# Pre-layernorm ReLU graph convolution with degree division and residual add

A Trainium2 kernel in raw Bass, and a series of changes to it. Each change is traced through the code, then its result is given.

The kernel first normalises `x` in 16 units of four row groups. VectorE takes the statistics and a Newton-refined inverse root, ScalarE normalises (VectorE does the first group of each unit) and rectifies, and the PE transposes each pair and multiplies it by `w_sb`; the scaled hidden rows are kept in `h_parts` as an fp16 value and an fp16 remainder. It then walks 64 row tiles of `adj` in four chunks each: SP loads a chunk into `adj_in`, VectorE makes a byte `mask`, sums it into `counts` and transposes it into one of eight `maskT` slots, and the PE multiplies each slot by `h_parts` into one of two `ps_y` banks. ScalarE and VectorE add the value and remainder halves into `acc`, GpSimd (VectorE for the last two tiles) removes the scale, and the column counts give the degrees through a small matmul into `ps_m`. `x` is loaded again in 16 batches, most of them near the end, into `x_wait` and into buffers that have become free, and each finished batch is stored. Counting semaphores order the engines and the DMAs against each other, including the reuse of `early`, `mask`, `adj_in` and `maskT`, whose slots 5 to 7 also serve as `hs`.

## The reference

~~~python
import numpy as np
import jax
import jax.numpy as jnp
def _softmax(x, axis=-1):
    return jax.nn.softmax(x, axis=axis)
def _gelu(x):
    return jax.nn.gelu(x, approximate=True)
def _silu(x):
    return jax.nn.silu(x)
def _sigmoid(x):
    return jax.nn.sigmoid(x)
def _layernorm(x, axis=-1, eps=1e-05):
    m = jnp.mean(x, axis=axis, keepdims=True)
    v = jnp.var(x, axis=axis, keepdims=True)
    return (x - m) / jnp.sqrt(v + eps)
def _scatter_add(tgt, idx, src, axis=0):
    return tgt.at[idx].add(src)
def _segment_sum(src, seg, n):
    return jax.ops.segment_sum(src, seg, n)
kernel_name = 'mk_adj_preln_d1_adj_r2_ccc0b9'
def setup_inputs(seed: int=0):
    np.random.seed(seed)
    _w = jnp.asarray
    def _rec_inputs():
        import jax
        import jax.numpy as jnp
        _gk = jax.random.key(seed)
        x = -0.0002928 + 1 * jax.random.normal(jax.random.fold_in(_gk, 1), (8192, 256), jnp.float32)
        _a = jax.random.bernoulli(jax.random.fold_in(_gk, 2), 0.00195312, (8192, 8192))
        _a = jnp.logical_or(_a, jnp.eye(8192, dtype=bool))
        _af = _a.astype(jnp.float32)
        adj = _af
        return (x, adj)
    x, adj = _rec_inputs()
    def _L0_gnn_setup():
        import jax, jax.numpy as jnp
        import numpy as np
        N = 4096
        F_IN = 256
        F_OUT = 256
        DENSITY = 0.01
        key = jax.random.key(seed)
        k_x, k_adj, k_w, k_b = jax.random.split(key, 4)
        input_features = jax.random.normal(k_x, (N, F_IN), dtype=jnp.float32)
        adj = (jax.random.uniform(k_adj, (N, N)) < DENSITY).astype(jnp.float32)
        idx = jnp.arange(N)
        adj = adj.at[idx, idx].set(1.0)
        W = jax.random.normal(k_w, (F_IN, F_OUT), dtype=jnp.float32) / np.sqrt(F_IN)
        b = jax.random.normal(k_b, (F_OUT,), dtype=jnp.float32) * 0.01
        return {'input_features': input_features, 'adj': adj, 'W': W, 'b': b}
    _L0_gnn_all = _L0_gnn_setup()
    _L0_gnn_in = {k: v for k, v in _L0_gnn_all.items() if k in ('W', 'b')}
    del _L0_gnn_all
    return {'x': x, 'adj': adj, 'L0_gnn_W': _L0_gnn_in['W'], 'L0_gnn_b': _L0_gnn_in['b']}
def reference(x, adj, L0_gnn_W, L0_gnn_b):
    import jax
    import jax.numpy as jnp
    def _L0_gnn_ref(input_features, adj, W, b):
        import jax, jax.numpy as jnp
        import numpy as np
        N = 4096
        F_IN = 256
        F_OUT = 256
        DENSITY = 0.01
        A = (adj != 0).astype(input_features.dtype)
        hidden = input_features @ W + b
        deg = jnp.sum(A, axis=0)
        return A @ hidden / deg[:, None]
    h = jnp.maximum(_layernorm(x, axis=-1), 0.0)
    x = x + _L0_gnn_ref(h, adj, L0_gnn_W, L0_gnn_b)
    return x
_drawn_inputs = setup_inputs
def setup_inputs(seed=0):
    import zlib
    import numpy as np
    out = dict(_drawn_inputs(seed))
    spreads = {}
    factors = {'L0_gnn_b': 6.034}
    for name, (base, spread) in spreads.items():
        noise = np.random.default_rng([zlib.crc32(name.encode()), seed]).standard_normal(out[name].shape)
        drawn = base * np.exp(spread * noise) if base else spread * noise
        out[name] = jnp.asarray(drawn.astype(out[name].dtype))
    for name, factor in factors.items():
        out[name] = (out[name] * factor).astype(out[name].dtype)
    return out
~~~

## The kernel

This version passes the check below.

~~~python
from contextlib import ExitStack
import numpy as np
import concourse.bass as bass
from concourse import mybir
FP32 = mybir.dt.float32
FP16 = mybir.dt.float16
FP8 = mybir.dt.float8e5
I32 = mybir.dt.int32
U32 = mybir.dt.uint32
U16 = mybir.dt.uint16
U8 = mybir.dt.uint8
ALU = mybir.AluOpType
ACT = mybir.ActivationFunctionType
AX = mybir.AxisListType
P = 128
QUADS = 4
QP = P // QUADS
MASK_INT = 4
MASK_FP8 = 2.0 ** -14
LN_EPS = 1e-5
FP16_TOP = 2.0 ** 14
def gnn_kernel(nc, x, adj, w, b, out):
    N, F = x.shape
    TILES = N // P
    QUARTER = N // QUADS
    CHUNKS = 4
    RUN = QUARTER // CHUNKS
    BLOCKS = RUN // P
    LANES = 4
    GROUPS = N // P
    CG = GROUPS // CHUNKS
    PAIRS = GROUPS // 2
    CP = PAIRS // CHUNKS
    FH = F // P
    SLOTS = 2 * CHUNKS
    BODIES = TILES // 2
    SEG = 4
    SEGS = BODIES // SEG
    assert (2 * SEG + 1) * 4 * MASK_INT < 256
    XB = 4
    BATCHES = TILES // XB
    ADJ_X = 2 * CHUNKS
    UNITS = GROUPS // LANES
    LOADS = [(0, 1), (1, 1), (2, 2), (4, 4), (8, 4), (12, 4)]
    assert LOADS[-1][0] + LOADS[-1][1] == UNITS and LANES == 4
    ctx = ExitStack()
    with ctx:
        def sb(name, shape, dt):
            return ctx.enter_context(nc.sbuf_tensor(name, shape, dt))
        def pb(name):
            return ctx.enter_context(nc.psum_tensor(name, [P, 512], FP32))
        def sem(name):
            return ctx.enter_context(nc.semaphore(name))
        h_parts = sb("h_parts", [P, GROUPS, 2 * F], FP16)
        acc = sb("acc", [P, TILES * F], FP32)
        xs = acc[:, :].rearrange("p (g f) -> p g f", f=F)
        adj_in = sb("adj_in", [P, CHUNKS, 4 * RUN], FP32)
        mask = sb("mask", [P, 2, 4 * RUN], U8)
        maskT = sb("maskT", [P, SLOTS, 4 * RUN], FP8)
        counts = sb("counts", [P, CHUNKS, RUN], U8)
        halves = sb("halves", [P, 2 * RUN], U8)
        fours = sb("fours", [P, RUN], U8)
        x_wait = sb("x_wait", [P, XB * F], FP32)
        early = sb("early", [P, 2 * XB * F], FP32)
        rel = early[:, 0:4 * F].rearrange("p (u g f) -> p u g f", u=2, g=2)
        w_sb = early[:, 4 * F:4 * F + FH * F].rearrange("p (h f) -> p h f", h=FH)
        b_all = early[:, 6 * F:7 * F]
        ident = early[:, 7 * F:7 * F + P]
        ones = early[:, 7 * F + P:7 * F + 2 * P]
        assert FH == 2 and 2 * P == F
        col_sum = sb("col_sum", [P, QUARTER], FP16)
        hs = maskT[:, SLOTS - 3:SLOTS, :].bitcast(FP32)
        low = sb("low", [P, 2, F], FP32)
        b_col = sb("b_col", [P, FH], FP32)
        w_top = sb("w_top", [P, FH], FP32)
        bound = sb("bound", [P, FH], FP32)
        pow2 = sb("pow2", [P, FH], FP32)
        scale = sb("scale", [P, FH], FP32)
        unscale_all = sb("unscale_all", [P, F], FP32)
        diag = low[:, :, :].rearrange("p i (h m) -> p i h m", h=FH)
        quad = sb("quad", [P, QUADS], FP16)
        stats = sb("stats", [P, 2 * LANES, 6], FP32)
        mv = sb("mv", [P, GROUPS, 2], FP32)
        veps = sb("veps", [P, GROUPS], FP32)
        rvar = sb("rvar", [P, GROUPS], FP32)
        root = sb("root", [P, GROUPS], FP32)
        newt = sb("newt", [P, 3, LANES], FP32)
        rstd = sb("rstd", [P, GROUPS], FP32)
        shift = sb("shift", [P, GROUPS], FP32)
        rdeg = sb("rdeg", [P, TILES], FP32)
        deg_q = sb("deg_q", [P, TILES], FP32)
        ps_x = [pb("ps_x0"), pb("ps_x1")]
        ps_h = [pb("ps_h0"), pb("ps_h1")]
        ps_y = [pb("ps_y0"), pb("ps_y1")]
        ps_m = pb("ps_m")
        s_adj = [sem(f"adj_loaded{c}") for c in range(CHUNKS)]
        s_x = [sem(f"x_loaded{n}") for n in range(len(LOADS))]
        s_w = sem("w_loaded")
        s_bias = sem("bias_loaded")
        s_const = sem("constants_made")
        s_ident = sem("ident_zeroed")
        s_wT = sem("w_transposed")
        s_scale_step = sem("scale_step")
        s_bcast = sem("scales_broadcast")
        s_ws = sem("weights_scaled")
        s_ln = sem("layernorm_step")
        s_rvar = sem("inverse_variance_ready")
        s_root = sem("root_ready")
        s_rstd = sem("rstd_ready")
        s_stats = sem("unit_statistics")
        s_xn0 = sem("first_group_normalized")
        s_xn = sem("pair_normalized")
        s_xT = sem("pair_transposed")
        s_relu = sem("pair_relu_done")
        s_hid = sem("pair_hidden_in_psum")
        s_hs = sem("pair_hidden_in_sbuf")
        s_hi = sem("pair_value_written")
        s_lo = sem("pair_remainder_written")
        s_mask = sem("mask_made")
        s_maskT = sem("mask_transposed")
        s_halves = sem("half_sums")
        s_fours = sem("sums_over_c")
        s_count = sem("counts_added")
        s_zero = sem("counts_zeroed")
        s_used = sem("maskT_used")
        s_low = sem("low_copied")
        s_acc = sem("tile_added")
        s_unscaled = sem("tile_unscaled")
        s_sums = sem("column_sums_flushed")
        s_deg = sem("degrees_in_psum")
        s_rdeg = sem("degree_step")
        s_xl = [sem(f"x_again{n}") for n in range(BATCHES)]
        s_fin = sem("batch_final")
        s_scaled4 = sem("fourth_tile_scaled")
        s_fin4 = sem("fourth_tile_final")
        s_out = sem("out_stored")
        block = ctx.enter_context(nc.Block())
        adj_v = adj.rearrange("(t c r) (q k n) -> q k r t c n", c=4, r=QP, q=QUADS, k=CHUNKS)
        x_v = x.rearrange("(q b w l) f -> q w b (l f)", q=QUADS, w=QP, l=LANES)
        xs_v = acc[:, :].rearrange("p (b n) -> p b n", n=LANES * F)
        x_rows = x.rearrange("(t p) f -> p t f", p=P)
        out_rows = out.rearrange("(t p) f -> p t f", p=P)
        def x_again(n):
            if n < ADJ_X:
                at = adj_in[:, n // 2, :][:, (n % 2) * XB * F:(n % 2 + 1) * XB * F]
            elif n < ADJ_X + 2:
                at = early[:, (n - ADJ_X) * XB * F:(n - ADJ_X + 1) * XB * F]
            elif n == ADJ_X + 2:
                at = x_wait[:, :]
            elif n == ADJ_X + 3:
                at = mask[:, :, :].bitcast(FP32).rearrange("p k n -> p (k n)")
            elif n < ADJ_X + 6:
                at = maskT[:, 2 * (n - ADJ_X - 4):2 * (n - ADJ_X - 4) + 2, :].bitcast(FP32)\
                    .rearrange("p k n -> p (k n)")
            else:
                return x_again(n - ADJ_X - 6)
            return at.rearrange("p (t f) -> p t f", f=F)
        def stationary(slot, blk, lane):
            return maskT[:, slot, :].rearrange("p (b m l) -> p b m l", b=BLOCKS, l=LANES)[:, blk, :, lane]
        @block.sync
        def _(sp):
            def load_adj(tile, chunk):
                for q in range(QUADS):
                    sp.dma_start(adj_in[QP * q:QP * q + QP, chunk, :].rearrange("r (c n) -> r c n", c=4),
                                 adj_v[q, chunk, :, bass.ds(tile, 1), :, :].rearrange("r t c n -> r (t c) n"))\
                      .then_inc(s_adj[chunk], 16)
            for n, (b0, nb) in enumerate(LOADS):
                for q in range(QUADS):
                    sp.dma_start(xs_v[QP * q:QP * q + QP, b0:b0 + nb, :],
                                 x_v[q, :, b0:b0 + nb, :]).then_inc(s_x[n], 16)
                if n >= 3:
                    load_adj(0, n - 3)
            load_adj(0, CHUNKS - 1)
            def load_tiles(first, end):
                with sp.Fori(first, end) as tile:
                    for k in range(CHUNKS):
                        sp.wait_ge(s_mask, tile * CHUNKS + (k + 1 - CHUNKS))
                        load_adj(tile, k)
            def load_x(n):
                sp.dma_start(x_again(n), x_rows[:, XB * n:XB * (n + 1), :]).then_inc(s_xl[n], 16)
            load_tiles(1, 4 * SEG)
            sp.wait_ge(s_hs, PAIRS)
            for n in range(ADJ_X, ADJ_X + 3):
                load_x(n)
            load_tiles(4 * SEG, TILES)
            for n in range(ADJ_X):
                if n % 2 == 0:
                    sp.wait_ge(s_mask, (TILES - 1) * CHUNKS + n // 2 + 1)
                load_x(n)
            sp.wait_ge(s_maskT, TILES * CHUNKS)
            load_x(ADJ_X + 3)
            late = {2: (2, ADJ_X + 4), 6: (4, ADJ_X + 5)}
            for n in range(BATCHES):
                sp.wait_ge(s_fin, n + 1)
                if n < BATCHES - 1:
                    sp.wait_ge(s_fin4, n + 1)
                end = XB * (n + 1) if n < BATCHES - 1 else TILES - 1
                sp.dma_start(out_rows[:, XB * n:end, :], xs[:, XB * n:end, :]).then_inc(s_out, 16)
                if n + ADJ_X + 6 < BATCHES:
                    load_x(n + ADJ_X + 6)
                if n in late:
                    used, batch = late[n]
                    sp.wait_ge(s_used, (TILES - 2) * CHUNKS + used)
                    load_x(batch)
            sp.wait_ge(s_fin, BATCHES + 1)
            sp.dma_start(out_rows[:, TILES - 1:TILES, :], xs[:, TILES - 1:TILES, :]).then_inc(s_out, 16)
            sp.wait_ge(s_out, 16 * (BATCHES + 1))
        @block.gpsimd
        def _(pool):
            nc.gpsimd.memset(ident, 0.0).then_inc(s_ident, 1)
            pool.wait_ge(s_ident, 1)
            nc.gpsimd.affine_select(out=ident, in_=ident, compare_op=ALU.not_equal, fill=1.0,
                                    base=0, pattern=[[-1, P]], channel_multiplier=1).then_inc(s_const, 1)
            nc.gpsimd.memset(ones, 1.0).then_inc(s_const, 1)
            nc.gpsimd.memset(counts[:, :, :].bitcast(U32), 0)
            nc.gpsimd.memset(col_sum[:, :], 0.0).then_inc(s_zero, 1)
            def remainder(u):
                pool.wait_ge(s_hi, u + 1)
                nc.gpsimd.tensor_tensor(h_parts[:, 2 * u:2 * u + 2, F:2 * F],
                                        hs[:, u % 3, :].rearrange("p (g f) -> p g f", g=2),
                                        h_parts[:, 2 * u:2 * u + 2, 0:F], ALU.subtract).then_inc(s_lo, 1)
            for u in range(PAIRS):
                remainder(u)
            with pool.Fori(0, TILES - 2) as tile:
                pool.wait_ge(s_acc, tile + 1)
                nc.gpsimd.tensor_tensor(acc[:, bass.ds(tile * F, F)], acc[:, bass.ds(tile * F, F)],
                                        unscale_all[:, :], ALU.mult).then_inc(s_unscaled, 1)
            for n in range(BATCHES - 1):
                tile = XB * n + XB - 1
                pool.wait_ge(s_xl[n], 16)
                pool.wait_ge(s_scaled4, n + 1)
                nc.gpsimd.tensor_tensor(xs[:, tile, :], xs[:, tile, :], x_again(n)[:, XB - 1, :],
                                        ALU.add).then_inc(s_fin4, 1)
        @block.scalar
        def _(act):
            act.dma_start(w_sb, w.rearrange("(h p) f -> p h f", p=P)).then_inc(s_w, 16)
            act.dma_start(b_all, b.rearrange("(o f) -> o f", o=1).broadcast_to([P, F]))\
               .then_inc(s_bias, 16)
            act.dma_start(b_col[:, :], b.rearrange("(h p) -> p h", p=P),
                          allow_slow_non_contiguous=True).then_inc(s_bias, 16)
            def take_root(m):
                act.wait_ge(s_rvar, m + 1)
                nc.scalar.activation(root[:, LANES * m:LANES * (m + 1)], rvar[:, LANES * m:LANES * (m + 1)],
                                     ACT.Sqrt).then_inc(s_root, 1)
            def normalize(u):
                if u % 2 == 0:
                    act.wait_ge(s_rstd, u // 2 + 1)
                for g in (2 * u, 2 * u + 1):
                    if g % LANES:
                        last = nc.scalar.activation(xs[:, g, :], xs[:, g, :], ACT.Identity,
                                                    bias=shift[:, g:g + 1], scale=rstd[:, g:g + 1])
                last.then_inc(s_xn, 1)
            def rectify(u):
                act.wait_ge(s_xT, u + 1)
                if u >= 2:
                    act.wait_ge(s_hid, u - 1)
                nc.scalar.activation(rel[:, u % 2, :, :], ps_x[u % 2][:, :].rearrange("p (g f) -> p g f", g=2),
                                     ACT.Relu).then_inc(s_relu, 1)
            def value(u):
                act.wait_ge(s_hs, u + 1)
                nc.scalar.activation(h_parts[:, 2 * u:2 * u + 2, 0:F],
                                     hs[:, u % 3, :].rearrange("p (g f) -> p g f", g=2),
                                     ACT.Copy).then_inc(s_hi, 1)
            take_root(0)
            normalize(0)
            normalize(1)
            take_root(1)
            act.wait_ge(s_bcast, 1)
            assert FP16_TOP * MASK_FP8 == 1.0
            nc.scalar.activation(unscale_all[:, :], ps_m[:, F:2 * F], ACT.Copy)
            for m in range(UNITS):
                rectify(2 * m)
                if m + 1 < UNITS:
                    normalize(2 * m + 2)
                if m > 0:
                    value(2 * m - 1)
                rectify(2 * m + 1)
                if m + 2 < UNITS:
                    take_root(m + 2)
                if m + 1 < UNITS:
                    normalize(2 * m + 3)
                value(2 * m)
            value(PAIRS - 1)
            def copy_low(tile, bank, first):
                act.wait_ge(s_used, tile * CHUNKS + CHUNKS)
                if not first:
                    act.wait_ge(s_acc, tile - 1)
                nc.scalar.activation(low[:, bank, :], ps_y[bank][:, F:2 * F], ACT.Copy).then_inc(s_low, 1)
            for bank in range(2):
                copy_low(bank, bank, True)
            with act.Fori(1, BODIES - 1) as body:
                for bank in range(2):
                    copy_low(body * 2 + bank, bank, False)
            act.wait_ge(s_rdeg, 2)
            for n in range(BATCHES - 1):
                if n == (BATCHES - 1) // 2:
                    copy_low(TILES - 2, 0, False)
                tile = XB * n + XB - 1
                act.wait_ge(s_unscaled, tile + 1)
                nc.scalar.activation(xs[:, tile, :], xs[:, tile, :], ACT.Copy,
                                     scale=rdeg[:, tile:tile + 1]).then_inc(s_scaled4, 1)
            copy_low(TILES - 1, 1, False)
        @block.vector
        def _(dve):
            nc.vector.memset(quad[:, :], 0.0).then_inc(s_scale_step, 1)
            dve.wait_ge(s_scale_step, 1)
            for q in range(QUADS):
                nc.vector.memset(quad[QP * q:QP * (q + 1), q:q + 1], 1.0)
            scale_steps = [1]
            def scale_step(ins):
                scale_steps[0] += 1
                ins.then_inc(s_scale_step, 1)
            def scale_wait():
                dve.wait_ge(s_scale_step, scale_steps[0])
            def diagonal(i, h):
                return nc.vector.tensor_scalar(diag[:, i, h, :], ident, (scale, pow2)[i][:, h:h + 1], None, ALU.mult)
            def scale_weights():
                dve.wait_ge(s_bcast, 1)
                for h in range(FH):
                    last = nc.vector.tensor_tensor(w_sb[:, h, :], w_sb[:, h, :], ps_m[:, 0:F], ALU.mult)
                last.then_inc(s_ws, 1)
            def scale_bias():
                nc.vector.tensor_tensor(b_all, b_all, ps_m[:, 0:F], ALU.mult)
            ln_steps = [0]
            def ln_step(ins):
                ln_steps[0] += 1
                ins.then_inc(s_ln, 1)
            def ln_wait():
                dve.wait_ge(s_ln, ln_steps[0])
            def statistics(m, i):
                if i == 0:
                    for n, (m0, _) in enumerate(LOADS):
                        if m == m0:
                            dve.wait_ge(s_x[n], 16 * QUADS)
                ins = nc.vector.bn_stats(stats[:, LANES * (m % 2) + i, :], xs[:, LANES * m + i, :])
                if i == LANES - 1:
                    ins.then_inc(s_stats, 1)
            def aggregate(m):
                dve.wait_ge(s_stats, m + 1)
                for i in range(LANES):
                    last = nc.vector.bn_aggr(mv[:, LANES * m + i, :], stats[:, LANES * (m % 2) + i, :])
                ln_step(last)
            def rows(t, m):
                return t[:, LANES * m:LANES * (m + 1)]
            def add_eps(m):
                ln_wait()
                ln_step(nc.vector.tensor_scalar(rows(veps, m), mv[:, LANES * m:LANES * (m + 1), 1], LN_EPS, None,
                                                ALU.add))
            def invert(m):
                ln_wait()
                nc.vector.reciprocal(rows(rvar, m), rows(veps, m)).then_inc(s_rvar, 1)
            def newton_square(m):
                dve.wait_ge(s_root, m + 1)
                ln_step(nc.vector.tensor_tensor(newt[:, 0, :], rows(root, m), rows(root, m), ALU.mult))
            def newton_times(m):
                ln_wait()
                ln_step(nc.vector.tensor_tensor(newt[:, 1, :], newt[:, 0, :], rows(veps, m), ALU.mult))
            def newton_factor(m):
                ln_wait()
                ln_step(nc.vector.tensor_scalar(newt[:, 2, :], newt[:, 1, :], -0.5, 1.5, ALU.mult, ALU.add))
            def newton_end(m):
                ln_wait()
                ln_step(nc.vector.tensor_tensor(rows(rstd, m), rows(root, m), newt[:, 2, :], ALU.mult))
            def shift_by(m):
                ln_wait()
                nc.vector.scalar_tensor_tensor(out=rows(shift, m), in0=mv[:, LANES * m:LANES * (m + 1), 0],
                                               scalar=-1.0, in1=rows(rstd, m),
                                               op0=ALU.mult, op1=ALU.mult).then_inc(s_rstd, 1)
            def normalize_first(m):
                g = LANES * m
                nc.vector.tensor_scalar(xs[:, g, :], xs[:, g, :], mv[:, g, 0:1], rstd[:, g:g + 1],
                                        ALU.subtract, ALU.mult).then_inc(s_xn0, 1)
            def add_bias(u):
                dve.wait_ge(s_hid, u + 1)
                if u >= 3:
                    dve.wait_ge(s_lo, u - 2)
                nc.vector.tensor_tensor(hs[:, u % 3, :].rearrange("p (g f) -> p g f", g=2),
                                        ps_h[u % 2][:, :].rearrange("p (g f) -> p g f", g=2),
                                        b_all[:, None, :].broadcast_to([P, 2, F]), ALU.add).then_inc(s_hs, 1)
            def make_mask(tile, k):
                dve.wait_ge(s_adj[k], tile * (16 * QUADS) + 16 * QUADS)
                nc.vector.tensor_scalar(mask[:, k % 2, :], adj_in[:, k, :], 0.0, float(MASK_INT),
                                        ALU.not_equal, ALU.mult).then_inc(s_mask, 1)
            def transpose_mask(tile, parity, k, refill):
                if refill:
                    dve.wait_ge(s_used, tile * CHUNKS + (k + 1 - SLOTS))
                nc.vector.transpose(
                    maskT[:, parity * CHUNKS + k, :].bitcast(U32).rearrange("p (b c r) -> p b c r", b=BLOCKS, c=4),
                    mask[:, k % 2, :].bitcast(U32).rearrange("p (c b w) -> p b c w", c=4, b=BLOCKS))\
                  .then_inc(s_maskT, 1)
            def halve(k):
                m16 = mask[:, k % 2, :].bitcast(U16)
                nc.vector.tensor_tensor(halves[:, :].bitcast(U16), m16[:, 0:RUN], m16[:, RUN:2 * RUN],
                                        ALU.add).then_inc(s_halves, 1)
            def quarter(n):
                h16 = halves[:, :].bitcast(U16)
                dve.wait_ge(s_halves, n + 1)
                nc.vector.tensor_tensor(fours[:, :].bitcast(U16), h16[:, 0:RUN // 2], h16[:, RUN // 2:RUN],
                                        ALU.add).then_inc(s_fours, 1)
            def count(n, k):
                dve.wait_ge(s_fours, n + 1)
                nc.vector.tensor_tensor(counts[:, k, :].bitcast(U16), counts[:, k, :].bitcast(U16),
                                        fours[:, :].bitcast(U16), ALU.add).then_inc(s_count, 1)
            def do_chunk(tile, parity, k, refill, count_before=True):
                make_mask(tile, k)
                if count_before:
                    count(tile * CHUNKS + (k - 1), (k - 1) % CHUNKS)
                dve.wait_ge(s_mask, tile * CHUNKS + (k + 1))
                halve(k)
                transpose_mask(tile, parity, k, refill)
                quarter(tile * CHUNKS + k)
            def add_low(tile, bank):
                dve.wait_ge(s_low, tile + 1)
                nc.vector.tensor_tensor(acc[:, bass.ds(tile * F, F)], ps_y[bank][:, 0:F], low[:, bank, :],
                                        ALU.add).then_inc(s_acc, 1)
            def flush(seg, last):
                dve.wait_ge(s_count, seg * (2 * SEG * CHUNKS) + (2 * SEG * CHUNKS - 1 + last))
                wide = col_sum[:, :].rearrange("p (k n) -> p k n", k=CHUNKS)
                nc.vector.tensor_tensor(wide, wide, counts[:, :, :], ALU.add).then_inc(s_sums, 1)
                if not last:
                    dve.wait_ge(s_sums, seg + 1)
                    nc.vector.memset(counts[:, :, :].bitcast(U32), 0).then_inc(s_zero, 1)
                    dve.wait_ge(s_zero, seg + 2)
            def body_steps(body):
                for parity in range(2):
                    for k in range(CHUNKS):
                        do_chunk(body * 2 + parity, parity, k, True)
                    add_low(body * 2 + (parity - 2), parity)
            dve.wait_ge(s_bias, 32)
            scale_step(nc.vector.scalar_tensor_tensor(out=bound[:, :], in0=b_col[:, :], scalar=-1.0,
                                                      in1=b_col[:, :], op0=ALU.mult, op1=ALU.max))
            dve.wait_ge(s_wT, 1)
            scale_step(nc.vector.tensor_reduce(w_top[:, :], ps_x[0][:, :].rearrange("p (h k) -> p h k", h=FH),
                                               AX.X, ALU.max, apply_absolute_value=True))
            statistics(0, 0)
            scale_wait()
            scale_step(nc.vector.scalar_tensor_tensor(out=bound[:, :], in0=w_top[:, :], scalar=float(F),
                                                      in1=bound[:, :], op0=ALU.mult, op1=ALU.add))
            statistics(0, 1)
            scale_wait()
            scale_step(nc.vector.tensor_scalar(bound[:, :], bound[:, :], 2.0 ** -100, None, ALU.max))
            statistics(0, 2)
            scale_wait()
            scale_step(nc.vector.tensor_scalar(pow2[:, :].bitcast(I32), bound[:, :].bitcast(I32), 0x7F800000, None,
                                               ALU.bitwise_and))
            statistics(0, 3)
            scale_wait()
            scale_step(nc.vector.reciprocal(scale[:, :], pow2[:, :]))
            aggregate(0)
            scale_wait()
            scale_step(nc.vector.tensor_scalar(scale[:, :], scale[:, :], FP16_TOP, None, ALU.mult))
            add_eps(0)
            dve.wait_ge(s_const, 1)
            diagonal(1, 0)
            invert(0)
            diagonal(1, 1)
            scale_wait()
            diagonal(0, 0)
            newton_square(0)
            scale_step(diagonal(0, 1))
            newton_times(0)
            newton_factor(0)
            newton_end(0)
            shift_by(0)
            normalize_first(0)
            for i in range(LANES):
                statistics(1, i)
            scale_weights()
            aggregate(1)
            scale_bias()
            add_eps(1)
            invert(1)
            for m in range(UNITS):
                ahead, after = m + 1 < UNITS, m + 2 < UNITS
                if ahead:
                    newton_square(m + 1)
                if after:
                    statistics(m + 2, 0)
                if ahead:
                    newton_times(m + 1)
                if after:
                    statistics(m + 2, 1)
                if ahead:
                    newton_factor(m + 1)
                if after:
                    statistics(m + 2, 2)
                if ahead:
                    newton_end(m + 1)
                if after:
                    statistics(m + 2, 3)
                if ahead:
                    shift_by(m + 1)
                    normalize_first(m + 1)
                if m == 0:
                    dve.wait_ge(s_zero, 1)
                else:
                    add_bias(2 * m - 1)
                if after:
                    aggregate(m + 2)
                    add_eps(m + 2)
                    invert(m + 2)
                add_bias(2 * m)
                chunk, part = m // BLOCKS, m % BLOCKS
                if chunk > 0 and part == 1:
                    make_mask(0, chunk - 1)
                    if chunk > 1:
                        count(chunk - 2, chunk - 2)
                elif chunk > 0 and part == 2:
                    halve(chunk - 1)
                    transpose_mask(0, 0, chunk - 1, False)
                    if chunk == CHUNKS - 1:
                        quarter(chunk - 1)
                        make_mask(0, chunk)
                        count(chunk - 1, chunk - 1)
                elif chunk > 0 and part == 3:
                    if chunk < CHUNKS - 1:
                        quarter(chunk - 1)
                    else:
                        dve.wait_ge(s_mask, CHUNKS)
                        halve(chunk)
                        transpose_mask(0, 0, chunk, False)
                        quarter(chunk)
            add_bias(PAIRS - 1)
            do_chunk(1, 1, 0, False)
            dve.wait_ge(s_lo, PAIRS)
            for k in range(1, CHUNKS):
                do_chunk(1, 1, k, False)
            with dve.Fori(1, SEG) as body:
                body_steps(body)
            flush(0, False)
            with dve.Fori(1, SEGS - 1) as seg:
                with dve.Fori(0, SEG) as r:
                    body_steps(seg * SEG + r)
                flush(seg, False)
            with dve.Fori((SEGS - 1) * SEG, BODIES - 1) as body:
                body_steps(body)
            for k in range(CHUNKS):
                do_chunk(TILES - 2, 0, k, True)
            add_low(TILES - 4, 0)
            for k in range(CHUNKS):
                n = (TILES - 1) * CHUNKS + k
                if k >= 2:
                    dve.wait_ge(s_maskT, n - 1)
                make_mask(TILES - 1, k)
                count(n - 1, (k - 1) % CHUNKS)
                dve.wait_ge(s_mask, n + 1)
                halve(k)
                if k in range(1, CHUNKS - 1):
                    transpose_mask(TILES - 1, 1, k - 1, True)
                quarter(n)
            count(TILES * CHUNKS - 1, CHUNKS - 1)
            flush(SEGS - 1, True)
            transpose_mask(TILES - 1, 1, CHUNKS - 2, True)
            transpose_mask(TILES - 1, 1, CHUNKS - 1, True)
            add_low(TILES - 3, 1)
            dve.wait_ge(s_deg, 1)
            nc.vector.tensor_scalar(deg_q[:, :].rearrange("p (q b) -> p b q", q=QUADS),
                                    ps_m[:, 0:TILES].rearrange("p (b q) -> p b q", q=QUADS),
                                    1.0 / MASK_INT, None, ALU.mult).then_inc(s_rdeg, 1)
            dve.wait_ge(s_rdeg, 1)
            nc.vector.reciprocal(rdeg[:, :], deg_q[:, :]).then_inc(s_rdeg, 1)
            dve.wait_ge(s_rdeg, 2)
            def finish(tile):
                return nc.vector.scalar_tensor_tensor(
                    out=xs[:, tile, :], in0=xs[:, tile, :], scalar=rdeg[:, tile:tile + 1],
                    in1=x_again(tile // XB)[:, tile % XB, :], op0=ALU.mult, op1=ALU.add)
            def unscale(tile):
                dve.wait_ge(s_acc, tile + 1)
                nc.vector.tensor_tensor(xs[:, tile, :], xs[:, tile, :], unscale_all[:, :], ALU.mult)\
                  .then_inc(s_unscaled, 1)
            for n in range(BATCHES - 1):
                dve.wait_ge(s_xl[n], 16)
                dve.wait_ge(s_unscaled, XB * (n + 1) - 1)
                for t in range(XB - 1):
                    last = finish(XB * n + t)
                last.then_inc(s_fin, 1)
            dve.wait_ge(s_unscaled, TILES - 2)
            add_low(TILES - 2, 0)
            unscale(TILES - 2)
            dve.wait_ge(s_xl[BATCHES - 1], 16)
            finish(TILES - 4)
            finish(TILES - 3)
            dve.wait_ge(s_unscaled, TILES - 1)
            finish(TILES - 2).then_inc(s_fin, 1)
            add_low(TILES - 1, 1)
            unscale(TILES - 1)
            dve.wait_ge(s_unscaled, TILES)
            finish(TILES - 1).then_inc(s_fin, 1)
        @block.tensor
        def _(pe):
            pe.wait_ge(s_const, 1)
            pe.wait_ge(s_w, 16)
            for fh in range(FH):
                for kh in range(FH):
                    last = nc.tensor.transpose(ps_x[0][:, (fh * FH + kh) * P:(fh * FH + kh + 1) * P],
                                               w_sb[:, kh, fh * P:(fh + 1) * P], ident)
            last.then_inc(s_wT, 1)
            pe.wait_ge(s_const, 2)
            pe.wait_ge(s_scale_step, 9)
            for i in range(2):
                for h in range(FH):
                    last = nc.tensor.matmul(ps_m[:, (i * FH + h) * P:(i * FH + h + 1) * P], ones,
                                            diag[:, i, h, :], start=True, stop=True)
            last.then_inc(s_bcast, 1)
            def transpose_pair(u):
                pe.wait_ge(s_xn0, u // 2 + 1)
                pe.wait_ge(s_xn, u + 1)
                if u >= 2:
                    pe.wait_ge(s_relu, u - 1)
                for g in range(2):
                    for h in range(FH):
                        last = nc.tensor.transpose(ps_x[u % 2][:, (g * FH + h) * P:(g * FH + h + 1) * P],
                                                   xs[:, 2 * u + g, h * P:(h + 1) * P], ident)
                last.then_inc(s_xT, 1)
            def multiply_pair(u):
                pe.wait_ge(s_relu, u + 1)
                if u == 0:
                    pe.wait_ge(s_ws, 1)
                if u >= 2:
                    pe.wait_ge(s_hs, u - 1)
                for g in range(2):
                    for h in range(FH):
                        last = nc.tensor.matmul(ps_h[u % 2][:, g * F:(g + 1) * F],
                                                rel[:, u % 2, g, h * P:(h + 1) * P], w_sb[:, h, :],
                                                start=(h == 0), stop=(h == FH - 1))
                last.then_inc(s_hid, 1)
            def multiply_chunk(tile, parity, k, reuse):
                pe.wait_ge(s_maskT, tile * CHUNKS + (k + 1))
                if k == 0 and reuse:
                    pe.wait_ge(s_acc, tile - 1)
                nc.tensor.nop(nofuse=True)
                for blk in range(BLOCKS):
                    for lane in range(LANES):
                        g = (k * BLOCKS + blk) * LANES + lane
                        last = nc.tensor.matmul(ps_y[parity][:, :], stationary(parity * CHUNKS + k, blk, lane),
                                                h_parts[:, g, :], start=(g == 0), stop=(g == GROUPS - 1))
                last.then_inc(s_used, 1)
            transpose_pair(0)
            for u in range(PAIRS):
                if u + 1 < PAIRS:
                    transpose_pair(u + 1)
                multiply_pair(u)
                k = (u + 1) // CP
                if (u + 1) % CP == 0 and k > 1:
                    pe.wait_ge(s_lo, (k - 1) * CP)
                    multiply_chunk(0, 0, k - 2, False)
            pe.wait_ge(s_lo, PAIRS)
            multiply_chunk(0, 0, CHUNKS - 1, False)
            for k in range(CHUNKS):
                multiply_chunk(1, 1, k, False)
            with pe.Fori(1, BODIES - 1) as body:
                for parity in range(2):
                    for k in range(CHUNKS):
                        multiply_chunk(body * 2 + parity, parity, k, True)
            pe.wait_ge(s_sums, SEGS)
            for blk in range(QUARTER // P):
                last = nc.tensor.matmul(ps_m[:, QUADS * blk:QUADS * (blk + 1)],
                                        col_sum[:, blk * P:(blk + 1) * P], quad[:, :],
                                        start=True, stop=True)
            last.then_inc(s_deg, 1)
            for parity in range(2):
                for k in range(CHUNKS):
                    multiply_chunk(TILES - 2 + parity, parity, k, True)
_INS = ["x", "adj", "L0_gnn_W", "L0_gnn_b"]
def kernel(**inputs):
    import concourse.bacc as bacc
    from concourse.bass_utils import run_bass_kernel_spmd
    nc = bacc.Bacc("TRN2", target_bir_lowering=False, num_devices=1)
    arrays, args = {}, []
    for name in _INS:
        a = np.ascontiguousarray(inputs[name])
        arrays[f"in_{name}_dram"] = a
        args.append(nc.dram_tensor(f"in_{name}_dram", a.shape, mybir.dt.from_np(a.dtype), kind="ExternalInput").ap())
    out = nc.dram_tensor("out_0_dram", inputs["x"].shape, FP32, kind="ExternalOutput").ap()
    gnn_kernel(nc, *args, out)
    r = run_bass_kernel_spmd(nc, [arrays], core_ids=[0])
    return r.results[0]["out_0_dram"]
~~~

## The check

Each version is built for the chip and then run in the instruction-level simulator with its race detector on. The run must end, and the outputs must be finite and agree with the reference within bounds. A version can fail by a data race (a PSUM bank conflict among them), a semaphore race, a deadlock, NaN or inf, wrong values, a read of memory that it has not written, or a refusal by the build. The simulator fills memory that was never written with NaN and refuses most reads of bytes that still belong to an earlier tile.

## Change 1, to the kernel above

~~~diff
--- before.py
+++ after.py
@@ -189,8 +189,10 @@
                 load_x(n)
             sp.wait_ge(s_maskT, TILES * CHUNKS)
             load_x(ADJ_X + 3)
-            late = {2: (2, ADJ_X + 4), 6: (4, ADJ_X + 5)}
             for n in range(BATCHES):
+                if n in (1, 2):
+                    sp.wait_ge(s_used, (TILES - 2) * CHUNKS + 2 * n)
+                    load_x(ADJ_X + 3 + n)
                 sp.wait_ge(s_fin, n + 1)
                 if n < BATCHES - 1:
                     sp.wait_ge(s_fin4, n + 1)
@@ -198,10 +200,6 @@
                 sp.dma_start(out_rows[:, XB * n:end, :], xs[:, XB * n:end, :]).then_inc(s_out, 16)
                 if n + ADJ_X + 6 < BATCHES:
                     load_x(n + ADJ_X + 6)
-                if n in late:
-                    used, batch = late[n]
-                    sp.wait_ge(s_used, (TILES - 2) * CHUNKS + used)
-                    load_x(batch)
             sp.wait_ge(s_fin, BATCHES + 1)
             sp.dma_start(out_rows[:, TILES - 1:TILES, :], xs[:, TILES - 1:TILES, :]).then_inc(s_out, 16)
             sp.wait_ge(s_out, 16 * (BATCHES + 1))
@@ -264,22 +262,18 @@
             take_root(0)
             normalize(0)
             normalize(1)
-            take_root(1)
-            act.wait_ge(s_bcast, 1)
-            assert FP16_TOP * MASK_FP8 == 1.0
-            nc.scalar.activation(unscale_all[:, :], ps_m[:, F:2 * F], ACT.Copy)
             for m in range(UNITS):
                 rectify(2 * m)
                 if m + 1 < UNITS:
-                    normalize(2 * m + 2)
+                    take_root(m + 1)
                 if m > 0:
                     value(2 * m - 1)
                 rectify(2 * m + 1)
-                if m + 2 < UNITS:
-                    take_root(m + 2)
+                if m + 1 < UNITS:
+                    normalize(2 * m + 2)
+                value(2 * m)
                 if m + 1 < UNITS:
                     normalize(2 * m + 3)
-                value(2 * m)
             value(PAIRS - 1)
             def copy_low(tile, bank, first):
                 act.wait_ge(s_used, tile * CHUNKS + CHUNKS)
@@ -317,10 +311,10 @@
             def scale_weights():
                 dve.wait_ge(s_bcast, 1)
                 for h in range(FH):
-                    last = nc.vector.tensor_tensor(w_sb[:, h, :], w_sb[:, h, :], ps_m[:, 0:F], ALU.mult)
-                last.then_inc(s_ws, 1)
-            def scale_bias():
+                    nc.vector.tensor_tensor(w_sb[:, h, :], w_sb[:, h, :], ps_m[:, 0:F], ALU.mult)
                 nc.vector.tensor_tensor(b_all, b_all, ps_m[:, 0:F], ALU.mult)
+                assert FP16_TOP * MASK_FP8 == 1.0
+                nc.vector.tensor_copy(unscale_all[:, :], ps_m[:, F:2 * F]).then_inc(s_ws, 1)
             ln_steps = [0]
             def ln_step(ins):
                 ln_steps[0] += 1
@@ -463,42 +457,38 @@
             newton_end(0)
             shift_by(0)
             normalize_first(0)
+            scale_weights()
             for i in range(LANES):
                 statistics(1, i)
-            scale_weights()
-            aggregate(1)
-            scale_bias()
-            add_eps(1)
-            invert(1)
             for m in range(UNITS):
                 ahead, after = m + 1 < UNITS, m + 2 < UNITS
                 if ahead:
-                    newton_square(m + 1)
+                    aggregate(m + 1)
                 if after:
                     statistics(m + 2, 0)
                 if ahead:
-                    newton_times(m + 1)
+                    add_eps(m + 1)
                 if after:
                     statistics(m + 2, 1)
                 if ahead:
-                    newton_factor(m + 1)
-                if after:
-                    statistics(m + 2, 2)
-                if ahead:
-                    newton_end(m + 1)
-                if after:
-                    statistics(m + 2, 3)
-                if ahead:
-                    shift_by(m + 1)
-                    normalize_first(m + 1)
+                    invert(m + 1)
                 if m == 0:
                     dve.wait_ge(s_zero, 1)
                 else:
                     add_bias(2 * m - 1)
+                if ahead:
+                    newton_square(m + 1)
                 if after:
-                    aggregate(m + 2)
-                    add_eps(m + 2)
-                    invert(m + 2)
+                    statistics(m + 2, 2)
+                if ahead:
+                    newton_times(m + 1)
+                if after:
+                    statistics(m + 2, 3)
+                if ahead:
+                    newton_factor(m + 1)
+                    newton_end(m + 1)
+                    shift_by(m + 1)
+                    normalize_first(m + 1)
                 add_bias(2 * m)
                 chunk, part = m // BLOCKS, m % BLOCKS
                 if chunk > 0 and part == 1:
~~~

This change reorders the layernorm steps on `dve` and `act`, moves the `unscale_all` copy and the bias scaling into `scale_weights`, and issues two late `x` loads earlier. Two things are to be checked: whether each wait on `s_rvar`, `s_root`, `s_rstd` and `s_hid` can be met in the new order, and whether `w_sb`, `b_all` and `unscale_all` are complete before their readers pass `s_ws`.

In unit `m`, `invert(m + 1)` brings `s_rvar` to m + 2 before `add_bias(2 * m - 1)`. That call needs `s_hid` at 2m, which rests on `rectify(2 * m - 1)` and, through `transpose_pair(2 * m)`, on `normalize(2 * m)`, both in `act`'s unit m − 1. `newton_square(m + 1)` needs `s_root` at m + 2; `take_root(m + 1)` follows `rectify(2 * m)`, which asks `s_hid` for 2m − 1. `shift_by(m + 1)` then lifts `s_rstd` to m + 2 for `normalize(2 * m + 2)`. No wait depends on work queued behind it.

`scale_weights` writes `w_sb`, then `b_all`, then `unscale_all`, whose copy carries `s_ws`. The Trainium skill's page "PSUM — Partial Sum Buffer" says that VectorE's queue is strict FIFO and that an increment on an engine instruction fires on its completion. The kernel above already lets the last of two `w_sb` writes carry `s_ws` for both, and here the increment on the last op covers all of them in the same way. `multiply_pair(0)` waits for `s_ws`, `add_bias(0)` for `s_hid` behind it, and `pool` for `s_acc` from a later `dve` op.

The late loads overwrite `maskT` slots 0–3 after `s_used` reaches 250 and 252, which cover their last readers.

Verdict: it passes the check.

Result: the version passed the check.

## Change 2, on top of change 1

~~~diff
--- before.py
+++ after.py
@@ -498,20 +498,12 @@
                 elif chunk > 0 and part == 2:
                     halve(chunk - 1)
                     transpose_mask(0, 0, chunk - 1, False)
-                    if chunk == CHUNKS - 1:
-                        quarter(chunk - 1)
-                        make_mask(0, chunk)
-                        count(chunk - 1, chunk - 1)
                 elif chunk > 0 and part == 3:
-                    if chunk < CHUNKS - 1:
-                        quarter(chunk - 1)
-                    else:
-                        dve.wait_ge(s_mask, CHUNKS)
-                        halve(chunk)
-                        transpose_mask(0, 0, chunk, False)
-                        quarter(chunk)
+                    quarter(chunk - 1)
+                    if m == UNITS - 1:
+                        do_chunk(0, 0, CHUNKS - 1, False)
+            do_chunk(1, 1, 0, False)
             add_bias(PAIRS - 1)
-            do_chunk(1, 1, 0, False)
             dve.wait_ge(s_lo, PAIRS)
             for k in range(1, CHUNKS):
                 do_chunk(1, 1, k, False)
~~~

This change handles the last chunk of tile 0 with `do_chunk` at the final unit, and places the first chunk of tile 1 before `add_bias(PAIRS - 1)`. Two things are to be checked: whether the `maskT` slot written by `do_chunk(1, 1, 0, False)` lies outside the slots of `hs` still in use, and whether each `fours` result enters `counts` exactly once before being overwritten.

`do_chunk(1, 1, 0, False)` writes slot `parity * CHUNKS + k` = 4. `hs` is `maskT[:, SLOTS - 3:SLOTS, :]`, slots 5 to 7, and `add_bias(PAIRS - 1)` writes `hs` index 31 % 3 = 1, slot 6. Slot 4 has no earlier tenant. Slots 5 to 7 are first overwritten by `do_chunk(1, 1, k, False)` for k from 1, still behind `dve.wait_ge(s_lo, PAIRS)`. From other engines the moved chunk needs only tile 1, chunk 0 of `adj`, which SP issues once `s_mask` is 1, so `add_bias(31)` is not held up by anything that needs it.

`quarter` fills `fours` at units 7, 11 and 15 for chunks 0, 1 and 2. `count(chunk - 2, chunk - 2)` takes chunk 0 at unit 9 and chunk 1 at unit 13. `do_chunk(0, 0, CHUNKS - 1, False)` counts chunk 2 before its own `quarter(3)`. `do_chunk(1, 1, 0, False)` counts number 3 into `counts` index (0 − 1) % 4 = 3 before `quarter(4)`. Each `count` waits for `s_fours` at n + 1, so every result is added once and then replaced.

Verdict: it passes the check.

Result: the version passed the check.

## Change 3, to the kernel above

~~~diff
--- before.py
+++ after.py
@@ -463,17 +463,13 @@
             newton_end(0)
             shift_by(0)
             normalize_first(0)
+            scale_weights()
             for i in range(LANES):
                 statistics(1, i)
-            scale_weights()
-            aggregate(1)
-            scale_bias()
-            add_eps(1)
-            invert(1)
             for m in range(UNITS):
                 ahead, after = m + 1 < UNITS, m + 2 < UNITS
                 if ahead:
-                    newton_square(m + 1)
+                    aggregate(m + 1)
                 if after:
                     statistics(m + 2, 0)
                 if ahead:
~~~

This change calls `scale_weights` earlier, drops the calls to `scale_bias`, `aggregate(1)`, `add_eps(1)` and `invert(1)`, and puts `aggregate(m + 1)` where `newton_square(m + 1)` stood. Two things are to be checked: whether `rvar`, `root` and `newt[:, 0, :]` hold each unit's own values when `take_root` and the Newton steps read them, and whether `b_all` carries the scale of `w_sb` in `add_bias`.

Before the loop, `add_eps(0)` and `invert(0)` are the only such calls left, so `veps` and `rvar` hold columns 0 to 3. At `m` = 0 the loop issues `aggregate(1)`, `statistics(2, 0)` and then `newton_times(1)`. That step multiplies `newt[:, 0, :]`, which still holds unit 0's square, by `rows(veps, 1)`, columns 4 to 7. The loop's own `add_eps(m + 2)` starts at unit 2, so no instruction writes those columns. The `ln_wait` in front is met by `aggregate(1)`, and `dve` reads `veps` where it was never written.

`take_root(1)` would likewise read unwritten `rvar`, but it waits for `s_rvar` at 2. That comes from `invert(2)`, queued behind `newton_times(1)`, so `veps` is met first.

`scale_weights` here scales only `w_sb`; `scale_bias` is now never called, so `add_bias` would add an unscaled `b_all`. The first `add_bias` also lies behind `newton_times(1)` on `dve`. The run stops at the read of `veps`, from which unit 1's `rstd` would have been made.

Verdict: it reads memory that it has not written, or goes out of bounds.

Result: the version read memory that it had not written, or went out of bounds.

~~~text
RuntimeError: Attempt to read data for sbuf tensor veps (id: 27) accessed memory that's uninitialized
~~~

## Change 4, on top of change 2

~~~diff
--- before.py
+++ after.py
@@ -178,11 +178,11 @@
                         load_adj(tile, k)
             def load_x(n):
                 sp.dma_start(x_again(n), x_rows[:, XB * n:XB * (n + 1), :]).then_inc(s_xl[n], 16)
-            load_tiles(1, 4 * SEG)
+            load_tiles(1, 2 * SEG)
             sp.wait_ge(s_hs, PAIRS)
             for n in range(ADJ_X, ADJ_X + 3):
                 load_x(n)
-            load_tiles(4 * SEG, TILES)
+            load_tiles(2 * SEG, TILES)
             for n in range(ADJ_X):
                 if n % 2 == 0:
                     sp.wait_ge(s_mask, (TILES - 1) * CHUNKS + n // 2 + 1)
@@ -514,27 +514,10 @@
                 with dve.Fori(0, SEG) as r:
                     body_steps(seg * SEG + r)
                 flush(seg, False)
-            with dve.Fori((SEGS - 1) * SEG, BODIES - 1) as body:
+            with dve.Fori((SEGS - 1) * SEG, BODIES) as body:
                 body_steps(body)
-            for k in range(CHUNKS):
-                do_chunk(TILES - 2, 0, k, True)
-            add_low(TILES - 4, 0)
-            for k in range(CHUNKS):
-                n = (TILES - 1) * CHUNKS + k
-                if k >= 2:
-                    dve.wait_ge(s_maskT, n - 1)
-                make_mask(TILES - 1, k)
-                count(n - 1, (k - 1) % CHUNKS)
-                dve.wait_ge(s_mask, n + 1)
-                halve(k)
-                if k in range(1, CHUNKS - 1):
-                    transpose_mask(TILES - 1, 1, k - 1, True)
-                quarter(n)
             count(TILES * CHUNKS - 1, CHUNKS - 1)
             flush(SEGS - 1, True)
-            transpose_mask(TILES - 1, 1, CHUNKS - 2, True)
-            transpose_mask(TILES - 1, 1, CHUNKS - 1, True)
-            add_low(TILES - 3, 1)
             dve.wait_ge(s_deg, 1)
             nc.vector.tensor_scalar(deg_q[:, :].rearrange("p (q b) -> p b q", q=QUADS),
                                     ps_m[:, 0:TILES].rearrange("p (b q) -> p b q", q=QUADS),
@@ -606,6 +589,12 @@
                                                 rel[:, u % 2, g, h * P:(h + 1) * P], w_sb[:, h, :],
                                                 start=(h == 0), stop=(h == FH - 1))
                 last.then_inc(s_hid, 1)
+            def hidden(k):
+                for u in range(k * CP, (k + 1) * CP):
+                    transpose_pair(u)
+                    if u > k * CP:
+                        multiply_pair(u - 1)
+                multiply_pair((k + 1) * CP - 1)
             def multiply_chunk(tile, parity, k, reuse):
                 pe.wait_ge(s_maskT, tile * CHUNKS + (k + 1))
                 if k == 0 and reuse:
@@ -617,15 +606,11 @@
                         last = nc.tensor.matmul(ps_y[parity][:, :], stationary(parity * CHUNKS + k, blk, lane),
                                                 h_parts[:, g, :], start=(g == 0), stop=(g == GROUPS - 1))
                 last.then_inc(s_used, 1)
-            transpose_pair(0)
-            for u in range(PAIRS):
-                if u + 1 < PAIRS:
-                    transpose_pair(u + 1)
-                multiply_pair(u)
-                k = (u + 1) // CP
-                if (u + 1) % CP == 0 and k > 1:
-                    pe.wait_ge(s_lo, (k - 1) * CP)
-                    multiply_chunk(0, 0, k - 2, False)
+            hidden(0)
+            for k in range(1, CHUNKS):
+                hidden(k)
+                pe.wait_ge(s_lo, k * CP)
+                multiply_chunk(0, 0, k - 1, False)
             pe.wait_ge(s_lo, PAIRS)
             multiply_chunk(0, 0, CHUNKS - 1, False)
             for k in range(CHUNKS):
@@ -634,15 +619,17 @@
                 for parity in range(2):
                     for k in range(CHUNKS):
                         multiply_chunk(body * 2 + parity, parity, k, True)
-            pe.wait_ge(s_sums, SEGS)
-            for blk in range(QUARTER // P):
-                last = nc.tensor.matmul(ps_m[:, QUADS * blk:QUADS * (blk + 1)],
-                                        col_sum[:, blk * P:(blk + 1) * P], quad[:, :],
-                                        start=True, stop=True)
-            last.then_inc(s_deg, 1)
-            for parity in range(2):
-                for k in range(CHUNKS):
-                    multiply_chunk(TILES - 2 + parity, parity, k, True)
+            for k in range(CHUNKS):
+                if k == CHUNKS - 2:
+                    pe.wait_ge(s_sums, SEGS)
+                    for blk in range(QUARTER // P):
+                        last = nc.tensor.matmul(ps_m[:, QUADS * blk:QUADS * (blk + 1)],
+                                                col_sum[:, blk * P:(blk + 1) * P], quad[:, :],
+                                                start=True, stop=True)
+                    last.then_inc(s_deg, 1)
+                multiply_chunk(TILES - 2, 0, k, True)
+            for k in range(CHUNKS):
+                multiply_chunk(TILES - 1, 1, k, True)
 _INS = ["x", "adj", "L0_gnn_W", "L0_gnn_b"]
 def kernel(**inputs):
     import concourse.bacc as bacc
~~~

This change groups the PE's hidden-layer work by chunk through `hidden`, moves the degree matmuls inside tile `TILES - 2`, splits `load_tiles` at `2 * SEG`, and runs the last tiles through `body_steps`. Two things are to be checked: whether `s_sums` reaches `SEGS` without any `multiply_chunk` queued behind its wait, and whether the `s_lo` and `s_maskT` waits between `hidden` calls can always be met.

The last `body_steps` asks `s_used` for at most 63 × 4 + 4 − 8 = 248, and `add_low` for tile 61 needs `copy_low` at `s_used` 248. The PE loop through tile 61 gives exactly that, so `dve` reaches `flush(SEGS - 1, True)` and `s_sums` 8 without tile 62 being multiplied. Chunks 0 and 1 of tile 62 need `s_maskT` at 249 and 250, from body 31's transposes, and `s_acc` at 61, from its first `add_low`. The degree matmuls then open groups in `ps_m` while `ps_y[0]` is unfinished. The Trainium skill's page "PSUM — Partial Sum Buffer" limits what a first matmul clears to its own 2 KiB bank, and each tensor fills one.

`hidden(k)` ends with `multiply_pair(8k + 7)`, which waits for `s_hs` at 8k + 6, so `add_bias(8k + 5)` in unit 4k + 3 has ended. `transpose_mask(0, 0, k - 1, False)` was queued in unit 4k + 2, so `s_maskT` is at k. `act` issued `value(8k - 1)` before `rectify(8k + 1)`, so `pool` can bring `s_lo` to 8k. Both waits are met without later PE work.

Verdict: it passes the check.

Result: the version passed the check.
